# A change to a kernel

A Trainium2 kernel in Tile for eight cores. Each change is traced through the code before it is run; then its result is given, and at the end why.

## The inputs

From the reference program:

~~~python
kernel_name = 'mk_xattn_ffn_d1_seqx_r4_90013c'
~~~

The reference program's inputs, by name, type and shape, before any split over the cores:

~~~text
x: bfloat16 [4, 512, 512]
fside_BxS2xS2_0: bfloat16 [4, 512, 512]
ctx_1024: bfloat16 [4, 512, 256]
L0_ffn_gate_w: bfloat16 [8, 512]
L0_ffn_w1: bfloat16 [8, 512, 2048]
L0_ffn_b1: bfloat16 [8, 2048]
L0_ffn_w2: bfloat16 [8, 2048, 512]
L0_ffn_b2: bfloat16 [8, 512]
~~~

## The kernel

This version passes the check below.

~~~python
import concourse.bass as bass
import concourse.tile as tile
from concourse import mybir
from concourse.libnrt import CoreAddress, get_dma_mask_from_physical
from concourse.libnrt_rust import logical_to_physical_core_id
BF = mybir.dt.bfloat16
F16 = mybir.dt.float16
F32 = mybir.dt.float32
U32 = mybir.dt.uint32
U16 = mybir.dt.uint16
ALU = mybir.AluOpType
ACTF = mybir.ActivationFunctionType
AX = mybir.AxisListType
RND = 1536.0
EPS = 1e-6
LN_EPS = 1e-5
QMAX = 127.0
GROUPS = [list(range(8))]
PRE = 512
def input_shard_spec():
    return {
        "x": (("core_a", "core_b"), "hbm", None),
        "fside_BxS2xS2_0": (("core_a", "core_b"), None, None),
        "ctx_1024": (("core_a", "core_b"), None, None),
    }
def kernel(tc, ins, outs):
    nc = tc.nc
    x, guw, dw_in = ins["x"], ins["fside_BxS2xS2_0"], ins["ctx_1024"]
    gate_w, w1, b1, w2, b2 = (ins["L0_ffn_" + n] for n in ("gate_w", "w1", "b1", "w2", "b2"))
    out = outs[0]
    out_rows = out[:, :, :].rearrange("b s d -> (b s) d")
    V, S, G, PE = nc.vector, nc.scalar, nc.gpsimd, nc.tensor
    with tc.sbuf_pool(name="sb", bufs=1) as sb, tc.psum_pool(name="ps", bufs=7) as pp, \
            tc.psum_pool(name="pq", bufs=1) as pq:
        def T(shape, dt, name):
            return sb.tile(shape, dt, name=name)
        def P(shape, dt, name):
            return pp.tile(shape, dt, name=name, tag="ps")
        ident = T([128, 128], BF, "ident")
        identh = T([128, 128], F16, "identh")
        ones = T([128, 128], BF, "ones")
        xt = T([128, 2, 512], BF, "xt")
        w = T([128, 4, 512], BF, "w")
        dw = T([128, 4, 256], BF, "dw")
        gw = T([8, 512], BF, "gw")
        b1r = T([128, 128], BF, "b1r")
        w1p = T([128, 8, 4, PRE], BF, "w1p")
        gat = [T([128, 8, 512], BF, f"gat{t}") for t in range(2)]
        amall = T([16, 128], BF, "amall")
        lgall = T([1, 8, 8], F32, "lgall")
        epsb = T([128, 1], F32, "epsb")
        dum = T([128, 1], F32, "dum")
        wrm = T([128, 512], BF, "wrm")
        wps = pq.tile([128, 512], F32, name="wps", tag="pq")
        def warm(n, cols=256):
            for _ in range(n):
                PE.matmul(wps[:, 0:cols], ones[:], wrm[:, 0:cols], start=True, stop=True)
        def dummy(func):
            S.activation(dum[:], epsb[:], func)
        axall = T([32, 128], BF, "axall")
        with tc.manual_schedule():
            xr = x[0].rearrange("(t p) d -> p t d", p=128)
            wr = guw[0].rearrange("(t p) d -> p t d", p=128)
            nc.sync.dma_start(out=xt[:, 0, :], in_=xr[:, 0, :])
            nc.scalar.dma_start(out=xt[:, 1, :], in_=xr[:, 1, :])
            nc.sync.dma_start(out=w[:, 0:2, :], in_=wr[:, 0:2, :])
            nc.scalar.dma_start(out=w[:, 2:4, :], in_=wr[:, 2:4, :])
            nc.sync.dma_start(out=dw[:], in_=dw_in[0].rearrange("(t p) d -> p t d", p=128))
            nc.sync.dma_start(out=gw[:], in_=gate_w[:, :])
            nc.sync.dma_start(out=b1r[:], in_=b1[:, :].rearrange("e (t p) -> (e t) p", p=128))
            G.memset(ident[:], 0.0)
            G.affine_select(out=ident[:], in_=ident[:], compare_op=ALU.not_equal, fill=1.0, base=0,
                            pattern=[[-1, 128]], channel_multiplier=1)
            V.memset(epsb[:], LN_EPS)
            V.memset(ones[:], 1.0)
            V.memset(wrm[:], 1.0)
            V.tensor_copy(identh[:], ident[:])
            dummy(ACTF.Sqrt)
            vpid = nc.vector.partition_id()
            partner = (vpid // 2) * 2 + (1 - vpid % 2)
        with tc.collective(replica_groups=GROUPS, sems=6,
                           shared_outs=[axall[:], amall[:], lgall[:], gat[0][:], gat[1][:]]) as cc, tc.manual_schedule():
            G.memset(gat[0][:], 0.0)
            xn = T([128, 2, 512], BF, "xn")
            st = T([128, 2, 6], F32, "st")
            mv = T([128, 2, 2], F32, "mv")
            sd = T([128, 2], F32, "sd")
            rs = T([128, 2], F32, "rs")
            xnT = T([128, 2, 4, 128], BF, "xnT")
            amx = T([128, 2, 4], BF, "amx")
            axo = T([128, 4], BF, "axo")
            wab = T([128, 4, 512], BF, "wab")
            wT = T([128, 4, 512], BF, "wT")
            ptx = []
            def xtrans(t):
                ps = P([128, 4, 128], BF, f"ptx{t}")
                for c in range(4):
                    PE.transpose(ps[:, c, :], xn[:, t, c * 128:(c + 1) * 128], ident[:])
                ptx.append(ps)
            def wtrans(src, dst, c, nm):
                ps = P([128, 512], BF, nm)
                for t in range(4):
                    PE.transpose(ps[:, t * 128:(t + 1) * 128], src[:, t, c * 128:(c + 1) * 128], ident[:])
                S.copy(dst[:, c, :], ps[:])
            def norm(dst, src, mvt, rst, t):
                V.tensor_scalar(dst[:, t, :], src[:, t, :], mvt[:, t, 0:1], rst[:, t:t + 1], ALU.subtract, ALU.mult)
            V.bn_stats(st[:, 0, :], xt[:, 0, :])
            V.bn_aggr(mv[:, 0, :], st[:, 0, :])
            S.activation(sd[:, 0:1], mv[:, 0, 1:2], ACTF.Sqrt, bias=epsb[:])
            V.bn_stats(st[:, 1, :], xt[:, 1, :])
            V.reciprocal(rs[:, 0:1], sd[:, 0:1])
            V.bn_aggr(mv[:, 1, :], st[:, 1, :])
            S.activation(sd[:, 1:2], mv[:, 1, 1:2], ACTF.Sqrt, bias=epsb[:])
            norm(xn, xt, mv, rs, 0)
            V.reciprocal(rs[:, 1:2], sd[:, 1:2])
            norm(xn, xt, mv, rs, 1)
            S.activation(wab[:, 0:2, :], w[:, 0:2, :], ACTF.Abs)
            S.activation(wab[:, 2:4, :], w[:, 2:4, :], ACTF.Abs)
            warm(9, 512)
            xtrans(0)
            xtrans(1)
            def maxrow(dst, src):
                V.tensor_reduce(dst, src, AX.X, ALU.max, apply_absolute_value=True)
            def spread(own, n, allt, sem, nm):
                rp = P([n, 128], BF, nm + "_rp")
                PE.transpose(rp[:], own[:], ident[:])
                row = T([n, 128], BF, nm + "_row")
                V.tensor_copy(row[:], rp[:])
                return cc.remote_dma_broadcast_einops(allt[:], row[:], remote_sem=sem, repeat="R p f -> S (R p) f")
            for t in range(2):
                maxrow(amx[:, t, :], ptx[t][:])
            V.tensor_tensor(axo[:], amx[:, 0, :], amx[:, 1, :], ALU.max)
            incx = spread(axo, 4, axall, cc.sems[5], "ax")
            G.memset(gat[1][:], 0.0)
            dab = T([128, 4, 256], BF, "dab")
            S.activation(dab[:], dw[:], ACTF.Abs)
            for t in range(2):
                S.copy(xnT[:, t, :, :], ptx[t][:])
            V.tensor_tensor(wab[:, 0:2, :], wab[:, 0:2, :], wab[:, 2:4, :], ALU.max)
            V.tensor_tensor(wab[:, 0, :], wab[:, 0, :], wab[:, 1, :], ALU.max)
            V.tensor_tensor(dab[:, 0:2, :], dab[:, 0:2, :], dab[:, 2:4, :], ALU.max)
            for c in range(2):
                wtrans(w, wT, c, f"wt{c}")
            warm(5)
            pw = P([128, 4, 128], BF, "pw")
            for c in range(4):
                PE.transpose(pw[:, c, :], wab[:, 0, c * 128:(c + 1) * 128], ident[:])
            for c in range(2, 4):
                wtrans(w, wT, c, f"wt{c}")
            def recips(a, own, n, name):
                am = T([128, n], F32, name + "_am")
                raw_ = T([128, n], F32, name + "_raw")
                of = T([128, n], F32, name + "_of")
                V.tensor_scalar(am[:], a[:], EPS, None, ALU.max)
                V.tensor_scalar(of[:], a[:], EPS * EPS, EPS, ALU.mult, ALU.max)
                V.reciprocal(raw_[:], am[:])
                V.tensor_tensor(of[:], of[:], own[:], ALU.max)
                return raw_, of
            aw = T([128, 4], F32, "aw")
            V.tensor_reduce(aw[:], pw[:], AX.X, ALU.max)
            V.tensor_tensor(dab[:, 0, :], dab[:, 0, :], dab[:, 1, :], ALU.max)
            raw, axf = recips(aw, axo, 4, "w")
            pd = P([128, 2, 128], BF, "pd")
            for c in range(2):
                PE.transpose(pd[:, c, :], dab[:, 0, c * 128:(c + 1) * 128], ident[:])
            adw = T([128, 2], F32, "adw")
            V.tensor_reduce(adw[:], pd[:], AX.X, ALU.max)
            def smooth(allt, sem, inc, of, raw_, n, name, pre):
                cc.wait_inc(sem, inc, acquire=[allt[:]])
                ap_ = P([128, 8 * n], BF, name + "_ap")
                PE.transpose(ap_[:], allt[:], ident[0:8 * n, 0:8 * n])
                pre()
                q = T([128, n], F32, name + "_q")
                for c in range(n):
                    V.tensor_scalar(q[:, c:c + 1], ap_[:, bass.ds(partner * n + c, 1)], of[:, c:c + 1], raw_[:, c:c + 1],
                                    ALU.max, ALU.mult)
                s_ = T([128, n], F32, name + "_s")
                S.activation(s_[:], q[:], ACTF.Sqrt)
                si = T([128, n], F32, name + "_i")
                V.reciprocal(si[:], s_[:])
                d = T([128, n, 128], BF, name + "_d")
                di = T([128, n, 128], BF, name + "_di")
                for c in range(n):
                    V.tensor_scalar(di[:, c, :], ident[:], si[:, c:c + 1], None, ALU.mult)
                    S.activation(d[:, c, :], ident[:], ACTF.Copy, scale=s_[:, c:c + 1])
                return d, di
            dwT = T([128, 2, 512], BF, "dwT")
            dwps = []
            for c in range(2):
                ps = P([128, 512], BF, f"dwt{c}")
                for t in range(4):
                    PE.transpose(ps[:, t * 128:(t + 1) * 128], dw[:, t, c * 128:(c + 1) * 128], ident[:])
                dwps.append(ps)
            warm(4)
            ds1, ds1i = smooth(axall, cc.sems[5], incx, axf, raw, 4, "s1", lambda: warm(8))
            def preload(lo, hi):
                V.memset(w1p[:, :, 0, lo:lo + 1], 0.0)
                for e in range(8):
                    nc.sync.dma_start(out=w1p[:, e, :, lo:hi], in_=w1[e, :, lo:hi].rearrange("(c p) f -> p c f", p=128))
            preload(0, PRE // 2)
            for c in range(2):
                S.copy(dwT[:, c, :], dwps[c][:])
            wxn = {}
            def scaled(name, lhs, dsx, nch):
                ps = P([128, nch * 128], F32, name)
                for c in range(nch):
                    PE.matmul(ps[:, c * 128:(c + 1) * 128], lhs(c), dsx[:, c, :], start=True, stop=True)
                wxn[name] = ps
            rm = T([128, 6], F32, "rm")
            sc = T([128, 6], BF, "sc")
            scf = T([128, 6], F32, "scf")
            mm = T([128, 6], F32, "mm")
            qn = T([128, 6, 512], F16, "qn")
            xq = T([128, 4, 256], BF, "xq")
            wq = T([128, 4, 512], BF, "wq")
            order = [("x", 0, 0), ("x", 1, 1), ("w", 0, 2), ("w", 2, 3), ("w", 1, 4), ("w", 3, 5)]
            def lhs_of(kind, t):
                if kind == "x":
                    return lambda c: xnT[:, t, c, :]
                return lambda c: wT[:, c, t * 128:(t + 1) * 128]
            for kind, t, i in order:
                scaled(f"ws{i}", lhs_of(kind, t), ds1 if kind == "w" else ds1i, 4)
            def red(i):
                V.tensor_reduce(rm[:, i:i + 1], wxn[f"ws{i}"][:], AX.X, ALU.max, apply_absolute_value=True)
            def mkscale(i, n=2):
                V.tensor_scalar(sc[:, i:i + n], rm[:, i:i + n], EPS, 1.0 / QMAX, ALU.max, ALU.mult)
            def mkm(i, n=2):
                V.reciprocal(mm[:, i:i + n], sc[:, i:i + n])
                G.tensor_copy(scf[:, i:i + n], sc[:, i:i + n])
            def quant(i):
                S.activation(qn[:, i, :], wxn[f"ws{i}"][:], ACTF.Copy, bias=RND, scale=mm[:, i:i + 1])
            tp = {}
            def qtrans(i):
                ps = P([128, 4, 128], F16, f"qt{i}")
                for c in range(4):
                    PE.transpose(ps[:, c, :], qn[:, i, c * 128:(c + 1) * 128], identh[:])
                tp[i] = ps
            def qevac(i, dst, t):
                V.tensor_scalar(dst[:, :, t * 128:(t + 1) * 128], tp[i][:], RND, None, ALU.subtract)
            xd = T([128, 2, 512], BF, "xd")
            tx = {}
            def xdeq(t):
                V.tensor_scalar(xd[:, t, :], qn[:, t, :], RND, scf[:, t:t + 1], ALU.subtract, ALU.mult)
            def xqtrans(t):
                ps = P([128, 4, 128], BF, f"xqt{t}")
                for c in range(4):
                    PE.transpose(ps[:, c, :], xd[:, t, c * 128:(c + 1) * 128], ident[:])
                tx[t] = ps
            def xevac(t):
                V.tensor_copy(xq[:, :, t * 128:(t + 1) * 128], tx[t][:])
            red(0); red(1); mkscale(0)
            red(2); mkm(0)
            quant(0); quant(1)
            warm(8)
            red(3); mkscale(2)
            red(4); mkm(2)
            quant(2); quant(3)
            xdeq(0); mkscale(4, 1)
            xqtrans(0)
            xdeq(1)
            xqtrans(1)
            red(5); mkm(4, 1)
            quant(4)
            mkscale(5, 1)
            qtrans(2)
            xevac(0)
            mkm(5, 1)
            quant(5)
            warm(2)
            qtrans(3)
            xevac(1)
            dummy(ACTF.Silu)
            qevac(2, wq, 0)
            qevac(3, wq, 2)
            hps = {}
            def gateup(j):
                hp = P([128, 2, 256], F32, f"hp{j}")
                for k in range(2):
                    o = j + 2 * k
                    for c in range(4):
                        PE.matmul(hp[:, k, :], wq[:, c, o * 128:(o + 1) * 128], xq[:, c, :], start=(c == 0), stop=(c == 3))
                hps[j] = hp
            qtrans(4)
            gateup(0)
            qtrans(5)
            qevac(4, wq, 1); qevac(5, wq, 3)
            gateup(1)
            warm(6)
            aT = T([128, 2, 256], BF, "aT")
            sil = T([128, 2, 256], BF, "sil")
            amo = T([128, 2], BF, "amo")
            for j in range(2):
                S.activation(sil[:, j, :], hps[j][:, 0, :], ACTF.Silu, scale=scf[:, 2 + 2 * j:3 + 2 * j])
                V.scalar_tensor_tensor(aT[:, j, :], hps[j][:, 1, :], scf[:, 3 + 2 * j:4 + 2 * j], sil[:, j, :],
                                       ALU.mult, ALU.mult)
                maxrow(amo[:, j:j + 1], aT[:, j, :])
            dummy(ACTF.Sqrt)
            inc = spread(amo, 2, amall, cc.sems[0], "am")
            for t in range(2):
                V.tensor_copy(dum[0:1, :], gat[t][0:1, 0, 0:1])
            radw, amf = recips(adw, amo, 2, "dw")
            gp = P([128, 4, 8], BF, "gp")
            for c in range(4):
                PE.transpose(gp[:, c, :], gw[:, c * 128:(c + 1) * 128], ident[0:8, 0:8])
            gT = T([128, 4, 8], BF, "gT")
            gTf = T([128, 4, 8], F32, "gTf")
            S.copy(gT[:], gp[:])
            S.copy(gTf[:], gp[:])
            b1p = P([128, 128], BF, "b1p")
            PE.transpose(b1p[:], b1r[:], ident[:])
            b1T = T([128, 8, 16], F32, "b1T")
            S.copy(b1T[:].rearrange("p e t -> p (e t)"), b1p[:])
            for e in range(8):
                PE.matmul(wps[:, 0:128], w1p[:, e, 0, 0:128], wrm[:, 0:128], start=True, stop=True)
            warm(4)
            ds2, ds2i = smooth(amall, cc.sems[0], inc, amf, radw, 2, "s2", lambda: warm(4))
            preload(PRE // 2, PRE)
            rm2 = T([128, 6], F32, "rm2")
            sc2 = T([128, 6], BF, "sc2")
            scf2 = T([128, 6], F32, "scf2")
            mm2 = T([128, 6], F32, "mm2")
            qn2 = T([128, 6, 256], F16, "qn2")
            aq = T([128, 2, 256], BF, "aq")
            dq = T([128, 2, 512], BF, "dq")
            p2 = {}
            def scaled2(i0, lhs, dsx):
                ps = P([128, 2, 256], F32, f"w2s_{i0}")
                for k in range(2):
                    for c in range(2):
                        PE.matmul(ps[:, k, c * 128:(c + 1) * 128], lhs(k, c), dsx[:, c, :], start=True, stop=True)
                p2[i0] = ps
            def red2(i0):
                V.tensor_reduce(rm2[:, i0:i0 + 2], p2[i0][:], AX.X, ALU.max, apply_absolute_value=True)
            def mkscale2(i0, n):
                V.tensor_scalar(sc2[:, i0:i0 + n], rm2[:, i0:i0 + n], EPS, 1.0 / QMAX, ALU.max, ALU.mult)
            def mkm2(i0, n):
                V.reciprocal(mm2[:, i0:i0 + n], sc2[:, i0:i0 + n])
                G.tensor_copy(scf2[:, i0:i0 + n], sc2[:, i0:i0 + n])
            def quant2(i0):
                for k in range(2):
                    S.activation(qn2[:, i0 + k, :], p2[i0][:, k, :], ACTF.Copy, bias=RND, scale=mm2[:, i0 + k:i0 + k + 1])
            t2 = {}
            def qtrans2(i0):
                ps = P([128, 2, 2, 128], F16, f"q2t_{i0}")
                for k in range(2):
                    for c in range(2):
                        PE.transpose(ps[:, c, k, :], qn2[:, i0 + k, c * 128:(c + 1) * 128], identh[:])
                t2[i0] = ps
            def qevac2(i0, dst, lo):
                V.tensor_scalar(dst[:, :, lo:lo + 256], t2[i0][:].rearrange("p c k o -> p c (k o)"), RND, None, ALU.subtract)
            scaled2(2, lambda k, c: dwT[:, c, k * 128:(k + 1) * 128], ds2)
            scaled2(4, lambda k, c: dwT[:, c, (k + 2) * 128:(k + 3) * 128], ds2)
            scaled2(0, lambda k, c: aT[:, c, k * 128:(k + 1) * 128], ds2i)
            dqn = T([128, 4, 256], BF, "dqn")
            def ddeq(k):
                V.tensor_scalar(dqn[:, k, :], qn2[:, 2 + k, :], RND, scf2[:, 2 + k:3 + k], ALU.subtract, ALU.mult)
            def dtrans(k0):
                ps = P([128, 2, 2, 128], BF, f"dqt_{k0}")
                for k in range(2):
                    for c in range(2):
                        PE.transpose(ps[:, c, k, :], dqn[:, k0 + k, c * 128:(c + 1) * 128], ident[:])
                S.copy(dq[:, :, k0 * 128:k0 * 128 + 256], ps[:].rearrange("p c k o -> p c (k o)"))
            red2(2); red2(4); mkscale2(2, 4)
            mkm2(2, 4)
            quant2(2)
            quant2(4)
            red2(0); mkscale2(0, 2)
            ddeq(0); ddeq(1)
            mkm2(0, 2)
            warm(10)
            dtrans(0)
            for k in range(2):
                V.tensor_scalar(qn2[:, k, :], p2[0][:, k, :], mm2[:, k:k + 1], RND, ALU.mult, ALU.add)
            ddeq(2); ddeq(3)
            warm(2)
            qtrans2(0)
            dtrans(2)
            qevac2(0, aq, 0)
            x1 = T([128, 2, 512], F32, "x1")
            st2 = T([128, 2, 6], F32, "st2")
            mv2 = T([128, 2, 2], F32, "mv2")
            sd2 = T([128, 2], F32, "sd2")
            rs2 = T([128, 2], F32, "rs2")
            nb2 = T([128, 1], F32, "nb2")
            xn2 = T([128, 2, 512], BF, "xn2")
            yps = []
            for t in range(2):
                yp = P([128, 512], F32, f"yp{t}")
                for j in range(2):
                    PE.matmul(yp[:], aq[:, j, t * 128:(t + 1) * 128], dq[:, j, :], start=(j == 0), stop=(j == 1))
                yps.append(yp)
            warm(30)
            for t in range(2):
                V.scalar_tensor_tensor(x1[:, t, :], yps[t][:], scf2[:, t:t + 1], xt[:, t, :], ALU.mult, ALU.add)
            V.bn_stats(st2[:, 0, :], x1[:, 0, :])
            V.bn_aggr(mv2[:, 0, :], st2[:, 0, :])
            S.activation(sd2[:, 0:1], mv2[:, 0, 1:2], ACTF.Sqrt, bias=epsb[:])
            V.bn_stats(st2[:, 1, :], x1[:, 1, :])
            V.reciprocal(rs2[:, 0:1], sd2[:, 0:1])
            V.bn_aggr(mv2[:, 1, :], st2[:, 1, :])
            S.activation(sd2[:, 1:2], mv2[:, 1, 1:2], ACTF.Sqrt, bias=epsb[:])
            norm(xn2, x1, mv2, rs2, 0)
            V.reciprocal(rs2[:, 1:2], sd2[:, 1:2])
            norm(xn2, x1, mv2, rs2, 1)
            dummy(ACTF.Gelu_apprx_tanh)
            xsp = P([128, 4], F32, "xsp")
            for c in range(4):
                for t in range(2):
                    PE.matmul(xsp[:, c:c + 1], xn2[:, t, c * 128:(c + 1) * 128], ones[:, 0:1], start=(t == 0), stop=(t == 1))
            xs = T([128, 4], F32, "xs")
            V.tensor_copy(xs[:], xsp[:])
            lp = P([1, 8], F32, "lp")
            for c in range(4):
                PE.matmul(lp[:], xs[:, c:c + 1], gTf[:, c, :], start=(c == 0), stop=(c == 3))
            lr = T([1, 8], F32, "lr")
            V.tensor_copy(lr[:], lp[:])
            inc = cc.remote_dma_broadcast_einops(lgall[:], lr[:], remote_sem=cc.sems[1], repeat="R p f -> S p R f")
            xn2T = T([128, 4, 256], BF, "xn2T")
            for c0 in range(0, 4, 2):
                ps = P([128, 2, 256], BF, f"x2t{c0}")
                for k in range(2):
                    for t in range(2):
                        PE.transpose(ps[:, k, t * 128:(t + 1) * 128], xn2[:, t, (c0 + k) * 128:(c0 + k + 1) * 128], ident[:])
                (V.tensor_copy if c0 else S.copy)(xn2T[:, c0:c0 + 2, :], ps[:])
            Lp = P([128, 2, 8], F32, "Lp")
            for t in range(2):
                for c in range(4):
                    PE.matmul(Lp[:, t, :], xn2T[:, c, t * 128:(t + 1) * 128], gT[:, c, :], start=(c == 0), stop=(c == 3))
            L = T([128, 2, 8], F32, "L")
            V.tensor_copy(L[:], Lp[:])
            cc.wait_inc(cc.sems[1], inc, acquire=[lgall[:]])
            lsum = T([1, 8], F32, "lsum")
            V.tensor_reduce(lsum[:], lgall[:].rearrange("p r e -> p e r"), AX.X, ALU.add)
            top = T([1, 8], F32, "top")
            V.max(top[:], lsum[:])
            idx = T([1, 8], U32, "idx")
            V.max_index(idx[:], top[:], lsum[:])
            NR = 2048 - PRE
            w1s = [T([128, 4, NR], BF, f"w1s{k}") for k in range(2)]
            w2s = [T([128, 16, 512], BF, f"w2s{k}") for k in range(2)]
            b2s = T([128, 2, 512], BF, "b2s")
            warm(8)
            b1s = T([128, 2, 16], F32, "b1s")
            ls = T([128, 2, 2], F32, "ls")
            es = []
            ep = []
            ev = []
            def load(eng, k):
                return eng.value_load(idx[0:1, k:k + 1], min_val=0, max_val=7)
            for k in range(2):
                es.append(load(nc.sync, k))
                src = w1[bass.ds(es[k], 1), :, :].rearrange("e (c p) f -> p (e c) f", p=128)
                for lo in range(0, NR, 512):
                    nc.sync.dma_start(out=w1s[k][:, :, lo:lo + 512], in_=src[:, :, PRE + lo:PRE + lo + 512])
                ev.append(load(nc.vector, k))
                V.tensor_copy(b1s[:, k, :], b1T[:, bass.ds(ev[k], 1), :].rearrange("p e t -> p (e t)"))
            for k in range(2):
                nc.sync.dma_start(out=b2s[:, k, :], in_=b2[bass.ds(es[k], 1), :].to_broadcast([128, 512]))
                src = w2[bass.ds(es[k], 1), :, :].rearrange("e (t p) d -> p (e t) d", p=128)
                for q in range(4):
                    nc.sync.dma_start(out=w2s[k][:, q * 4:(q + 1) * 4, :], in_=src[:, q * 4:(q + 1) * 4, :])
                V.tensor_copy(ls[:, :, k:k + 1], L[:, :, bass.ds(ev[k], 1)])
            hT = [T([128, 16, 256], BF, f"hT{k}") for k in range(2)]
            def hid(k, f):
                ps = P([128, 256], F32, f"fh{k}_{f}")
                for c in range(4):
                    if f < PRE // 128:
                        lhs = w1p[:, bass.ds(ep[k], 1), c, f * 128:(f + 1) * 128].rearrange("p e f -> p (e f)")
                    else:
                        lhs = w1s[k][:, c, f * 128 - PRE:f * 128 - PRE + 128]
                    PE.matmul(ps[:], lhs, xn2T[:, c, :], start=(c == 0), stop=(c == 3))
                S.activation(hT[k][:, f, :], ps[:], ACTF.Gelu_apprx_tanh, bias=b1s[:, k, f:f + 1])
            for k in range(2):
                ep.append(load(nc.tensor, k))
                for f in range(PRE // 128):
                    hid(k, f)
            for k in range(2):
                for f in range(PRE // 128, 16):
                    hid(k, f)
            mx = T([128, 2], F32, "mx")
            V.tensor_tensor(mx[:], ls[:, :, 0], ls[:, :, 1], ALU.max)
            df = T([128, 2, 2], F32, "df")
            for k in range(2):
                V.tensor_tensor(df[:, :, k], ls[:, :, k], mx[:], ALU.subtract)
            ex = T([128, 2, 2], F32, "ex")
            S.activation(ex[:], df[:], ACTF.Exp)
            sm = T([128, 2], F32, "sm")
            V.tensor_tensor(sm[:], ex[:, :, 0], ex[:, :, 1], ALU.add)
            V.reciprocal(sm[:], sm[:])
            rw = T([128, 2, 2], F32, "rw")
            for k in range(2):
                V.tensor_tensor(rw[:, :, k], ex[:, :, k], sm[:], ALU.mult)
            for t in range(2):
                for k in range(2):
                    V.scalar_tensor_tensor(x1[:, t, :], b2s[:, k, :], rw[:, t, k:k + 1], x1[:, t, :], ALU.mult, ALU.add)
            fin = [T([128, 512], BF, f"fin{t}") for t in range(2)]
            acc = [T([128, 512], F32, f"acc{t}") for t in range(2)]
            ov = out_rows.rearrange("(r t p) d -> t p r d", t=2, p=128)
            def send(i, t, lo, hi):
                for arm in tc.SwitchCoreId([mybir.EngineType.Pool], n=128):
                    r = arm.logical % 8
                    base = arm.logical - r
                    p0 = logical_to_physical_core_id(base, arm.node_id_4)
                    if r == 0:
                        total = 0
                        for q in range(1, 8):
                            pq_ = logical_to_physical_core_id(base + q, arm.node_id_4)
                            total += get_dma_mask_from_physical(pq_, p0).bit_count()
                        cc.wait_inc(cc.sems[2 + i], total, acquire=[gat[t][:, :, lo:hi]])
                    else:
                        dst = CoreAddress.from_physical(p0)
                        cc.remote_dma(gat[t][:, r, lo:hi], fin[t][:, lo:hi], remote_sem=cc.sems[2 + i], pid=dst.pnc,
                                      routing_id=dst.rid, dma_engine_mask=get_dma_mask_from_physical(arm.pa.phys, p0))
            def store(t, lo, hi):
                nc.sync.dma_start(out=ov[t][:, 0:1, lo:hi], in_=fin[t][:, lo:hi].rearrange("p (o d) -> p o d", o=1))
                nc.sync.dma_start(out=ov[t][:, 1:8, lo:hi], in_=gat[t][:, 1:8, lo:hi])
            pieces = [(0, 0, 512), (1, 0, 256), (1, 256, 512)]
            for i, (t, lo, hi) in enumerate(pieces):
                for k in range(2):
                    ps = P([128, hi - lo], F32, f"fy{i}{k}")
                    for f in range(16):
                        PE.matmul(ps[:], hT[k][:, f, t * 128:(t + 1) * 128], w2s[k][:, f, lo:hi], start=(f == 0), stop=(f == 15))
                    if k == 0:
                        V.scalar_tensor_tensor(acc[t][:, lo:hi], ps[:], rw[:, t, 0:1], x1[:, t, lo:hi], ALU.mult, ALU.add)
                    else:
                        V.scalar_tensor_tensor(fin[t][:, lo:hi], ps[:], rw[:, t, 1:2], acc[t][:, lo:hi], ALU.mult, ALU.add)
                send(i, t, lo, hi)
                store(t, lo, hi)
~~~

## The check

Each version is built for the chip and then run in the instruction-level simulator with its race detector on. The run must end, and the outputs must be finite and agree with the reference within bounds. A version can fail by a data race, a semaphore race, a deadlock, NaN or inf, wrong values, a read of memory that it has not written, or a refusal by the build. The simulator fills memory that was never written with NaN and refuses most reads of bytes that still belong to an earlier tile. Tile gives a tile its slot at its first write; tiles of one tag take their slots in the order in which the code first writes them, while other ready work may be reordered; a deadlock over slots is found when the kernel is built.

## Change 1, to the kernel above

~~~diff
--- before.py
+++ after.py
@@ -78,7 +78,7 @@
             dummy(ACTF.Sqrt)
             vpid = nc.vector.partition_id()
             partner = (vpid // 2) * 2 + (1 - vpid % 2)
-        with tc.collective(replica_groups=GROUPS, sems=6,
+        with tc.collective(replica_groups=GROUPS, sems=7,
                            shared_outs=[axall[:], amall[:], lgall[:], gat[0][:], gat[1][:]]) as cc, tc.manual_schedule():
             G.memset(gat[0][:], 0.0)
             xn = T([128, 2, 512], BF, "xn")
@@ -110,38 +110,37 @@
             V.bn_stats(st[:, 1, :], xt[:, 1, :])
             V.reciprocal(rs[:, 0:1], sd[:, 0:1])
             V.bn_aggr(mv[:, 1, :], st[:, 1, :])
+            S.activation(wab[:, 0, :], w[:, 0, :], ACTF.Abs)
             S.activation(sd[:, 1:2], mv[:, 1, 1:2], ACTF.Sqrt, bias=epsb[:])
             norm(xn, xt, mv, rs, 0)
             V.reciprocal(rs[:, 1:2], sd[:, 1:2])
             norm(xn, xt, mv, rs, 1)
-            S.activation(wab[:, 0:2, :], w[:, 0:2, :], ACTF.Abs)
-            S.activation(wab[:, 2:4, :], w[:, 2:4, :], ACTF.Abs)
-            warm(9, 512)
+            for t in range(1, 4):
+                S.activation(wab[:, t, :], w[:, t, :], ACTF.Abs)
             xtrans(0)
             xtrans(1)
             def maxrow(dst, src):
                 V.tensor_reduce(dst, src, AX.X, ALU.max, apply_absolute_value=True)
-            def spread(own, n, allt, sem, nm):
+            def spread(own, n, allt, sem, nm, between=lambda: None):
                 rp = P([n, 128], BF, nm + "_rp")
                 PE.transpose(rp[:], own[:], ident[:])
                 row = T([n, 128], BF, nm + "_row")
+                between()
                 V.tensor_copy(row[:], rp[:])
                 return cc.remote_dma_broadcast_einops(allt[:], row[:], remote_sem=sem, repeat="R p f -> S (R p) f")
             for t in range(2):
                 maxrow(amx[:, t, :], ptx[t][:])
+            V.tensor_tensor(wab[:, 0:2, :], wab[:, 0:2, :], wab[:, 2:4, :], ALU.max)
             V.tensor_tensor(axo[:], amx[:, 0, :], amx[:, 1, :], ALU.max)
-            incx = spread(axo, 4, axall, cc.sems[5], "ax")
-            G.memset(gat[1][:], 0.0)
+            incx = spread(axo, 4, axall, cc.sems[6], "ax", lambda: V.tensor_tensor(
+                wab[:, 0, :], wab[:, 0, :], wab[:, 1, :], ALU.max))
             dab = T([128, 4, 256], BF, "dab")
             S.activation(dab[:], dw[:], ACTF.Abs)
             for t in range(2):
                 S.copy(xnT[:, t, :, :], ptx[t][:])
-            V.tensor_tensor(wab[:, 0:2, :], wab[:, 0:2, :], wab[:, 2:4, :], ALU.max)
-            V.tensor_tensor(wab[:, 0, :], wab[:, 0, :], wab[:, 1, :], ALU.max)
             V.tensor_tensor(dab[:, 0:2, :], dab[:, 0:2, :], dab[:, 2:4, :], ALU.max)
             for c in range(2):
                 wtrans(w, wT, c, f"wt{c}")
-            warm(5)
             pw = P([128, 4, 128], BF, "pw")
             for c in range(4):
                 PE.transpose(pw[:, c, :], wab[:, 0, c * 128:(c + 1) * 128], ident[:])
@@ -158,8 +157,8 @@
                 return raw_, of
             aw = T([128, 4], F32, "aw")
             V.tensor_reduce(aw[:], pw[:], AX.X, ALU.max)
+            raw, axf = recips(aw, axo, 4, "w")
             V.tensor_tensor(dab[:, 0, :], dab[:, 0, :], dab[:, 1, :], ALU.max)
-            raw, axf = recips(aw, axo, 4, "w")
             pd = P([128, 2, 128], BF, "pd")
             for c in range(2):
                 PE.transpose(pd[:, c, :], dab[:, 0, c * 128:(c + 1) * 128], ident[:])
@@ -171,9 +170,8 @@
                 PE.transpose(ap_[:], allt[:], ident[0:8 * n, 0:8 * n])
                 pre()
                 q = T([128, n], F32, name + "_q")
-                for c in range(n):
-                    V.tensor_scalar(q[:, c:c + 1], ap_[:, bass.ds(partner * n + c, 1)], of[:, c:c + 1], raw_[:, c:c + 1],
-                                    ALU.max, ALU.mult)
+                V.tensor_tensor(q[:], ap_[:, bass.ds(partner * n, n)], of[:], ALU.max)
+                V.tensor_tensor(q[:], q[:], raw_[:], ALU.mult)
                 s_ = T([128, n], F32, name + "_s")
                 S.activation(s_[:], q[:], ACTF.Sqrt)
                 si = T([128, n], F32, name + "_i")
@@ -181,25 +179,21 @@
                 d = T([128, n, 128], BF, name + "_d")
                 di = T([128, n, 128], BF, name + "_di")
                 for c in range(n):
-                    V.tensor_scalar(di[:, c, :], ident[:], si[:, c:c + 1], None, ALU.mult)
-                    S.activation(d[:, c, :], ident[:], ACTF.Copy, scale=s_[:, c:c + 1])
+                    V.tensor_scalar((di if n == 4 else d)[:, c, :], ident[:], (si if n == 4 else s_)[:, c:c + 1], None, ALU.mult)
+                for c in range(n):
+                    if n == 4:
+                        S.activation(d[:, c, :], ident[:], ACTF.Copy, scale=s_[:, c:c + 1])
+                    else:
+                        V.tensor_scalar(di[:, c, :], ident[:], si[:, c:c + 1], None, ALU.mult)
                 return d, di
             dwT = T([128, 2, 512], BF, "dwT")
-            dwps = []
-            for c in range(2):
-                ps = P([128, 512], BF, f"dwt{c}")
-                for t in range(4):
-                    PE.transpose(ps[:, t * 128:(t + 1) * 128], dw[:, t, c * 128:(c + 1) * 128], ident[:])
-                dwps.append(ps)
             warm(4)
-            ds1, ds1i = smooth(axall, cc.sems[5], incx, axf, raw, 4, "s1", lambda: warm(8))
+            ds1, ds1i = smooth(axall, cc.sems[6], incx, axf, raw, 4, "s1", lambda: warm(8))
             def preload(lo, hi):
                 V.memset(w1p[:, :, 0, lo:lo + 1], 0.0)
                 for e in range(8):
                     nc.sync.dma_start(out=w1p[:, e, :, lo:hi], in_=w1[e, :, lo:hi].rearrange("(c p) f -> p c f", p=128))
             preload(0, PRE // 2)
-            for c in range(2):
-                S.copy(dwT[:, c, :], dwps[c][:])
             wxn = {}
             def scaled(name, lhs, dsx, nch):
                 ps = P([128, nch * 128], F32, name)
@@ -248,11 +242,17 @@
                 tx[t] = ps
             def xevac(t):
                 V.tensor_copy(xq[:, :, t * 128:(t + 1) * 128], tx[t][:])
+            junk = T([128, 512], BF, "junk")
+            wsa = T([128, 2, 512], BF, "wsa")
+            def redabs(i):
+                S.activation(wsa[:, i - 2, :], wxn[f"ws{i}"][:], ACTF.Abs)
+                V.tensor_scalar(junk[:], wsa[:, i - 2, :], 0.0, None, ALU.max, ALU.max, accum_out=rm[:, i:i + 1])
             red(0); red(1); mkscale(0)
-            red(2); mkm(0)
+            redabs(2); mkm(0)
+            redabs(3)
             quant(0); quant(1)
             warm(8)
-            red(3); mkscale(2)
+            mkscale(2)
             red(4); mkm(2)
             quant(2); quant(3)
             xdeq(0); mkscale(4, 1)
@@ -266,6 +266,7 @@
             xevac(0)
             mkm(5, 1)
             quant(5)
+            G.memset(gat[1][:], 0.0)
             warm(2)
             qtrans(3)
             xevac(1)
@@ -281,11 +282,10 @@
                         PE.matmul(hp[:, k, :], wq[:, c, o * 128:(o + 1) * 128], xq[:, c, :], start=(c == 0), stop=(c == 3))
                 hps[j] = hp
             qtrans(4)
+            qtrans(5)
             gateup(0)
-            qtrans(5)
             qevac(4, wq, 1); qevac(5, wq, 3)
             gateup(1)
-            warm(6)
             aT = T([128, 2, 256], BF, "aT")
             sil = T([128, 2, 256], BF, "sil")
             amo = T([128, 2], BF, "amo")
@@ -299,6 +299,12 @@
             for t in range(2):
                 V.tensor_copy(dum[0:1, :], gat[t][0:1, 0, 0:1])
             radw, amf = recips(adw, amo, 2, "dw")
+            dwps = []
+            for c in range(2):
+                ps = P([128, 512], BF, f"dwt{c}")
+                for t in range(4):
+                    PE.transpose(ps[:, t * 128:(t + 1) * 128], dw[:, t, c * 128:(c + 1) * 128], ident[:])
+                dwps.append(ps)
             gp = P([128, 4, 8], BF, "gp")
             for c in range(4):
                 PE.transpose(gp[:, c, :], gw[:, c * 128:(c + 1) * 128], ident[0:8, 0:8])
@@ -310,6 +316,8 @@
             PE.transpose(b1p[:], b1r[:], ident[:])
             b1T = T([128, 8, 16], F32, "b1T")
             S.copy(b1T[:].rearrange("p e t -> p (e t)"), b1p[:])
+            for c in range(2):
+                S.copy(dwT[:, c, :], dwps[c][:])
             for e in range(8):
                 PE.matmul(wps[:, 0:128], w1p[:, e, 0, 0:128], wrm[:, 0:128], start=True, stop=True)
             warm(4)
@@ -359,14 +367,22 @@
                 for k in range(2):
                     for c in range(2):
                         PE.transpose(ps[:, c, k, :], dqn[:, k0 + k, c * 128:(c + 1) * 128], ident[:])
-                S.copy(dq[:, :, k0 * 128:k0 * 128 + 256], ps[:].rearrange("p c k o -> p c (k o)"))
-            red2(2); red2(4); mkscale2(2, 4)
-            mkm2(2, 4)
+                (V.tensor_copy if k0 else S.copy)(dq[:, :, k0 * 128:k0 * 128 + 256], ps[:].rearrange("p c k o -> p c (k o)"))
+            ws2a = T([128, 2, 512], BF, "ws2a")
+            def redabs2(i0, b):
+                S.activation(ws2a[:, b, :], p2[i0][:].rearrange("p k n -> p (k n)"), ACTF.Abs)
+                for k in range(2):
+                    V.tensor_scalar(junk[:, 0:256], ws2a[:, b, k * 256:k * 256 + 256], 0.0, None, ALU.max, ALU.max,
+                                    accum_out=rm2[:, i0 + k:i0 + k + 1])
+            red2(2); mkscale2(2, 2)
+            redabs2(4, 0); mkm2(2, 2); mkscale2(4, 2)
+            redabs2(0, 1)
             quant2(2)
+            mkm2(4, 2); mkscale2(0, 2)
             quant2(4)
-            red2(0); mkscale2(0, 2)
-            ddeq(0); ddeq(1)
+            ddeq(0)
             mkm2(0, 2)
+            ddeq(1)
             warm(10)
             dtrans(0)
             for k in range(2):
@@ -374,8 +390,8 @@
             ddeq(2); ddeq(3)
             warm(2)
             qtrans2(0)
+            S.activation(aq[:], t2[0][:].rearrange("p c k o -> p c (k o)"), ACTF.Copy, bias=-RND)
             dtrans(2)
-            qevac2(0, aq, 0)
             x1 = T([128, 2, 512], F32, "x1")
             st2 = T([128, 2, 6], F32, "st2")
             mv2 = T([128, 2, 2], F32, "mv2")
@@ -390,18 +406,25 @@
                     PE.matmul(yp[:], aq[:, j, t * 128:(t + 1) * 128], dq[:, j, :], start=(j == 0), stop=(j == 1))
                 yps.append(yp)
             warm(30)
-            for t in range(2):
-                V.scalar_tensor_tensor(x1[:, t, :], yps[t][:], scf2[:, t:t + 1], xt[:, t, :], ALU.mult, ALU.add)
-            V.bn_stats(st2[:, 0, :], x1[:, 0, :])
-            V.bn_aggr(mv2[:, 0, :], st2[:, 0, :])
-            S.activation(sd2[:, 0:1], mv2[:, 0, 1:2], ACTF.Sqrt, bias=epsb[:])
-            V.bn_stats(st2[:, 1, :], x1[:, 1, :])
-            V.reciprocal(rs2[:, 0:1], sd2[:, 0:1])
-            V.bn_aggr(mv2[:, 1, :], st2[:, 1, :])
-            S.activation(sd2[:, 1:2], mv2[:, 1, 1:2], ACTF.Sqrt, bias=epsb[:])
-            norm(xn2, x1, mv2, rs2, 0)
-            V.reciprocal(rs2[:, 1:2], sd2[:, 1:2])
-            norm(xn2, x1, mv2, rs2, 1)
+            sm1 = T([128, 2], F32, "sm1")
+            sq1 = T([128, 2], F32, "sq1")
+            mu = T([128, 2], F32, "mu")
+            var = T([128, 2], F32, "var")
+            sqj = T([128, 512], BF, "sqj")
+            for t in range(2):
+                V.scalar_tensor_tensor(x1[:, t, :], yps[t][:], scf2[:, t:t + 1], xt[:, t, :], ALU.mult, ALU.add,
+                                       accum_out=sm1[:, t:t + 1])
+                S.activation(sqj[:], x1[:, t, :], ACTF.Square, accum_out=sq1[:, t:t + 1])
+            for t in range(2):
+                c = slice(t, t + 1)
+                V.tensor_scalar(mu[:, c], sm1[:, c], 1.0 / 512, None, ALU.mult)
+            V.tensor_tensor(var[:], mu[:], sm1[:], ALU.mult)
+            for t in range(2):
+                c = slice(t, t + 1)
+                V.tensor_tensor(var[:, c], sq1[:, c], var[:, c], ALU.subtract)
+                S.activation(sd2[:, c], var[:, c], ACTF.Sqrt, bias=epsb[:], scale=1.0 / 512)
+                V.reciprocal(rs2[:, c], sd2[:, c])
+                V.tensor_scalar(xn2[:, t, :], x1[:, t, :], mu[:, c], rs2[:, c], ALU.subtract, ALU.mult)
             dummy(ACTF.Gelu_apprx_tanh)
             xsp = P([128, 4], F32, "xsp")
             for c in range(4):
@@ -514,7 +537,7 @@
             def store(t, lo, hi):
                 nc.sync.dma_start(out=ov[t][:, 0:1, lo:hi], in_=fin[t][:, lo:hi].rearrange("p (o d) -> p o d", o=1))
                 nc.sync.dma_start(out=ov[t][:, 1:8, lo:hi], in_=gat[t][:, 1:8, lo:hi])
-            pieces = [(0, 0, 512), (1, 0, 256), (1, 256, 512)]
+            pieces = [(0, 0, 512), (1, 0, 256), (1, 256, 384), (1, 384, 512)]
             for i, (t, lo, hi) in enumerate(pieces):
                 for k in range(2):
                     ps = P([128, hi - lo], F32, f"fy{i}{k}")
~~~

### Trace

1. The hunks, in order.
- `sems=7`.
- The wab Abs is split per row, and one row goes ahead of the second Sqrt; `warm(9, 512)` is removed.
- `spread` gains `between`; the wab maxima move earlier; axall uses `cc.sems[6]`; `G.memset(gat[1])` and `warm(5)` leave this place.
- `recips` swaps with a dab max.
- `smooth` uses two `tensor_tensor` for q and chooses engines by n.
- The dwt transposes and dwT copies move late.
- `redabs` with wsa and junk serves ws2 and ws3.
- The gat[1] memset comes back after `quant(5)`.
- qt5 goes ahead of hp0; `warm(6)` is removed.
- The second quantization is reordered with `redabs2`, and aq is evacuated on ScalarE.
- The second layer norm uses sums; there are four output pieces.

2. Semaphores: pieces i=0..3 use `cc.sems[2 + i]`, that is 2, 3, 4, 5. amall has 0, lgall 1, axall 6. Seven semaphores cover indices 0..6. Had axall stayed on 5 it would meet piece 3; both its send and its wait now name 6.

3. wab: does the max read rows not yet made? ScalarE writes row 0, then rows 1..3; VectorE then does rows 0:2 against 2:4. Then `between` folds row 1 into row 0 ahead of the row copy, and pw transposes `wab[:, 0, ...]` afterwards. VectorE waits on ScalarE's Abs, and ScalarE waits only on `bn_aggr` and the reciprocal chain issued earlier, so no cycle. wps loses two warm runs; it is never read, so nothing needs them.

4. gat[1]: can a remote write land before the late memset? The memset precedes `V.tensor_copy(dum[0:1, :], gat[t][0:1, 0, 0:1])` in the code, and that read depends on it. VectorE later writes lr, whose broadcast increments `sems[1]`. Each sender passes `cc.wait_inc(cc.sems[1], inc, ...)` before lsum, the experts and fin. So every remote gat write follows the receiver's memset. The kept dum read closes this.

5. smooth: q was max(ap, of)*raw per column. Now `ap_[:, bass.ds(partner * n, n)]` gives columns 4*partner..+3, or 2*partner..+1, of 32 or 16. One input is PSUM, of is SBUF, so the Trainium skill's PSUM page (one PSUM tensor input for VectorE) is met. For n=2, d uses `s_` and di uses `si`; for n=4 di uses `si` and d uses `s_`. The returned pair keeps its meaning.

6. PSUM slots, seven of tag ps. ptx0, ptx1, ax_rp, wt0, wt1, pw and wt2 take the seven; wt3, pd, s1_ap, ws0..ws5, xqt0, xqt1, qt2..qt5, hp0 and hp1 each take one that an earlier tile has released. The releases ahead of hp1 include those by q, `quant(0)` to `quant(5)` and `xevac(0)`. Each release is issued ahead of its taker and rests on no later PE work, so the qt5/hp0 swap makes no cycle.

7. Slots onward: am_rp, dwt0, dwt1, gp, b1p, s2_ap, w2s_2, w2s_4, w2s_0, dqt_0, q2t_0, dqt_2, yp0, yp1, xsp and lp each take a slot that an earlier tile has released (both dwT copies are issued before smooth). dwT is written before `scaled2(2, ...)` reads it. No slot waits on a later instruction.

8. redabs: wsa rows 0 and 1 are written by ScalarE from ws2 and ws3; VectorE then does max with 0.0 and an accumulator reduced by `ALU.max` into F32 rm[2], rm[3]. Rows are nonnegative, so max with 0 changes nothing. Is rm written before `mkscale(2)`? Yes, both accumulators are issued ahead; `red(4)` and `red(5)` remain. `quant(0)` needs mm from `mkm(0)`, which needs only red(0), red(1). Rounding abs to bf16 costs up to half a bf16 step before sc is rounded to bf16 anyway, so at most a neighbouring scale results, and qn and scf use the same sc.

9. Second quantization: `mkscale2(2, 2)` follows red2(2); rm2[4:6] comes before `mkscale2(4, 2)`; rm2[0:2] before `mkscale2(0, 2)`. ddeq(0), ddeq(1) use scf2[2], scf2[3] from `mkm2(2, 2)`; ddeq(2), ddeq(3) use entries from `mkm2(4, 2)`. The VectorE `qn2[:, k]` follows `mkm2(0, 2)`. `redabs2(i0, b)` slices ws2a at k*256, matching [128,2,256]. p2[0] is read by ScalarE and later by VectorE, but VectorE's accumulator depends on the ScalarE result and stands between, so their bank reads are ordered.

10. aq: fp16 values 1536+q less 1536 in fp32 are integers of magnitude near 127, exact in bf16. The view "p c (k o)" gives [128,2,256], the shape of aq. `qevac2` is gone but aq has this writer before yp. dq's second half is copied by VectorE before yp.

11. Norm: sm1 sums x1 and sq1 sums squares, both F32. mu = sm1/512; var = sq1 − sm1²/512; Sqrt with scale 1/512 and epsb gives sqrt(variance + 1e-5). xn2 = (x1 − mu)·rs2, as before. sm1 for both t is written before the whole-tile `var[:]` product. Does the accumulator start from unwritten memory? The ScalarE tables page of the Trainium skill describes a sum in the engine's own accumulator, and sq1 is its output. For VectorE, the skill's two-instruction account has an accumulator read write the destination with no input from it, so sm1 and rm need no initial value.

12. Pieces: columns 256:384 and 384:512 are disjoint in gat[1], fin[1] and out; fy tiles hold 128 fp32 columns. Each store follows its own fin slice and, on core 0, its own acquire. The 256-byte rows fall under the 512 bytes where the skill's DMA page names read-modify-write; both stores are issued from sync and write separate bytes.

13. Space: large tiles come to about 192 KiB plus under 2 KiB of small ones; junk 1, wsa 2, ws2a 2 and sqj 1 add 6 KiB, near 200 of about 208 KiB. Over 5 KiB remains.

14. Weighing: no access is left unordered and no operand is illegal on the printed rules. The riskiest new access is remote data into gat[1] after its delayed memset, closed by the dum read ahead of the lgall broadcast. What remains is the accumulator operand forms and small rounding near a bound. The forecast is that it passes.

Verdict before the run: it passes the check (chance of passing: 82 in 100).

### Result

The version passed the check.

## Why change 1 passed

A near version read memory that it had not written, or went out of bounds:

~~~text
concourse.bass_interp.WorkerFailure: Worker process crashed during simulation: 1 (exit code 1), 2 (exit code 1), 3 (exit code 1), 4 (exit code 1), 5 (exit code 1), 6 (exit code 1), 7 (exit code 1), 8 (exit code 1)
Worker 1 raised RuntimeError: Attempt to read data for sbuf tensor mm2_510 (id: 74) accessed memory that's uninitialized
(The other workers' errors are in this exception's `raised`, and on stderr.)
~~~

From that version to this one:

~~~diff
--- before.py
+++ after.py
@@ -379,6 +379,6 @@
             redabs2(0, 1)
             quant2(2)
+            mkm2(4, 2); mkscale2(0, 2)
             quant2(4)
-            mkm2(4, 2); mkscale2(0, 2)
             ddeq(0)
             mkm2(0, 2)
~~~

The split of `mkm2(2, 4)` into smaller calls is the place most easily broken. `quant2(i0)` scales by `mm2[:, i0 + k:i0 + k + 1]`, so `quant2(4)` reads mm2 columns 4 and 5. Only `mkm2(4, 2)` writes those columns; `mkm2(2, 2)` gives 2 and 3, `mkm2(0, 2)` gives 0 and 1. In this version the line `mkm2(4, 2); mkscale2(0, 2)` stands between `quant2(2)` and `quant2(4)`, so the reciprocal is traced first and the ScalarE read depends on it.

The near version traces `quant2(4)` before that same line. Its run stopped with "Attempt to read data for sbuf tensor mm2_510 ... accessed memory that's uninitialized". The message names the tensor but not the reader; the code leaves only `quant2(4)`, since every other mm2 read has its writer ahead and the moved line is all that differs from the version that passed. The deciding rule comes from the code and the message: Tile takes dependencies from the order in which code is written, so a read placed before its only write has no producer.

The original kernel was protected by one `mkm2(2, 4)` ahead of both quantizations. On a chip the misplaced read would likely take stale bytes; not run.

The trace in hindsight. The forecast was right. Step 9 decided this place only in part: it paired the maxima in rm2 with `mkscale2`, and `ddeq` and VectorE's `qn2[:, k]` with `mkm2`, but never set `quant2(4)` and its mm2 columns 4 and 5 against `mkm2(4, 2)`.

Step 3 is false twice. "ScalarE waits only on `bn_aggr` and the reciprocal chain": the Abs reads `w`, loaded by DMA, and no ScalarE instruction there reads a reciprocal. "wps loses two warm runs": the change removes three, `warm(9, 512)`, `warm(5)` and `warm(6)`.

The pass settles for the checker step 14's doubts about accumulator forms and rounding. The sums in step 13 recount correctly.

To carry over. When one call that fills a range of scale columns is split into several, match each later reader's column indices to the call that writes them, and check that this call is written earlier in the code.
